# A change to a kernel

A Trainium2 kernel in raw Bass. Each change is traced through the code before it is run; then its result is given, and at the end why.

## The inputs

The reference program's inputs, by name, type and shape:

~~~text
x: float32 [32, 112, 256]
ctx_768: float32 [32, 375, 192]
L0_xattn_Wq: float32 [256, 1024]
L0_xattn_Wkv: float32 [192, 2048]
L0_xattn_Wproj: float32 [1024, 256]
L0_xattn_bproj: float32 [256]
L0_ffn_gate_w: float32 [256, 8]
L0_ffn_gate_up_w: float32 [8, 256, 1024]
L0_ffn_down_w: float32 [8, 512, 256]
~~~

## The kernel

This version passes the check below. Parts that the changes do not touch are left out, as marked.

~~~python
from contextlib import ExitStack
import numpy as np
import concourse.bass as bass
from concourse import mybir
from concourse.alu_op_type import AluOpType as ALU
F32 = mybir.dt.float32
F32R = mybir.dt.float32r
BF16 = mybir.dt.bfloat16
I32 = mybir.dt.int32
U32 = mybir.dt.uint32
ACT = mybir.ActivationFunctionType
AX = mybir.AxisListType
B, LQ, C = 32, 112, 256
LKV, CTX = 375, 192
H, DK = 16, 64
HD = H * DK
P = 128
NP = B // 2
KT, KR = 3, LKV // 3
LKE = LKV + 1
NJ = HD // P
HB = H // 2
CT = CTX - P
EPS = 1e-5
SCALE = DK ** -0.5
E, FF = 8, 512
TOK = B * LQ
CAP = TOK // P * P
# ... lines 29 to 34 stand in the diff
    out = []
    if step == 0 and odd:
        out += [("xT", 0), ("xT", 1)]
    if step % 2 == 1:
        out.append(("K", step // 2))
        if odd:
            out.append(("q", step // 2))
    if step in (2, 4, 6):
        out.append(("V", (1, step // 2 - 1)))
    if step in (10, 12, 14):
        out.append(("V", (0, step // 2 - 5)))
    if step == 8:
        out += [("yT", 0), ("yT", 1)]
    return [(odd, step, kind, a) for kind, a in out]
# ... lines 49 to 55 left out
class Ahead:
    def __init__(self, i):
        self.items = START if i is None else LAST if isinstance(i, int) and i == NP - 1 else PAIR
        k = 0 if i is None else i
        base = 0 if i is None else 1
        self.first = i is None
# ... lines 62 to 65 left out
    def at(self, odd, step):
# ... lines 67 to 83 left out
def known(v):
    return isinstance(v, int)
def there(v, end):
    return not known(v) or 0 <= v < end
def over_pairs(eng, body, first=1, end=NP - 1, tail=True):
    for i in range(first):
        body(i)
    with eng.Fori(first, end) as i:
        body(i)
    for i in range(end, NP):
# ... lines 94 to 107 stand in the diff
    return t[b] if known(b) else t[bass.ds(b, 1)].rearrange("o q c -> (o q) c")
def attention_and_experts(nc, x, ctx_in, Wq, Wkv, Wproj, bproj, gate_w, gate_up_w, down_w, out):
    x2_dram = nc.dram_tensor("x2_scratch", [B, LQ, C], F32).ap()
    bins = nc.dram_tensor("bins", [E * STRIDE + IDLE * P, C], F32).ap()
    y_dram = nc.dram_tensor("expert_rows", [NT * P, C], F32).ap()
    with ExitStack() as stack:
        base = (nc.sbuf_base + 63) // 64 * 64
        size = (nc.sbuf_usable_end - base) // 64 * 64 - 64
        stack.enter_context(nc.sbuf_tensor("arena", [P, size // 4], F32))
        place = {"at": base + 64}
        def sb(name, shape, dt):
            bytes_ = int(np.prod(shape[1:])) * (2 if dt == BF16 else 4)
            t = nc.alloc_sbuf_tensor_at(name, shape, dt, offset=place["at"])
            place["at"] += (bytes_ + 31) // 32 * 32
            assert place["at"] <= base + size, name
# ... lines 123 to 129 stand in the diff
        iota_e = sb("iota_e", [P, E], F32)
        le_mask = sb("le_mask", [P, E, E], F32)
        iota_tile = sb("iota_tile", [P, CAP // P], F32)
        iota_t = sb("iota_t", [P, NT], F32)
        iota_p = sb("iota_p", [P, E], F32)
        zero = sb("zero", [P, C], F32)
        running = sb("running", [P, E], F32)
        choice = sb("choice", [LQ, B, 2], F32)
        rank = sb("rank", [LQ, B, 2], F32)
# ... lines 139 to 147 stand in the diff
        WkvH = sb("WkvH", [P, 2 * HD], F32R)
        WkvL = sb("WkvL", [P, 2 * HD], F32R)
        WkvT = sb("WkvT", [P, 2 * HD], F32R)
        WkvU = sb("WkvU", [CT, 2 * HD], F32R)
        WpH = sb("WpH", [P, NJ, C], F32R)
        WpL = sb("WpL", [P, NJ, C], F32R)
        gw = sb("gw", [P, 2, E], F32)
        bias = sb("bias", [LQ, C], F32)
# ... lines 156 to 182 left out
        hn = sb("hn", [LQ, 2, C], F32)
# ... lines 184 to 195 left out
        bin_at = sb("bin_at", [LQ, E], F32)
        picked = sb("picked", [LQ, 2, E], F32)
        rank2 = sb("rank2", [LQ, 2], F32)
# ... lines 199 to 214 stand in the diff
        t_ee = sb("t_ee", [P, E, E], F32)
        cum = sb("cum", [P, E], F32)
        cum_ex = sb("cum_ex", [P, E], F32)
        t_te = sb("t_te", [P, NT, E], F32)
        t_tc = sb("t_tc", [P, NT, E], F32)
        e_of = sb("e_of", [P, NT], F32)
        prev = sb("prev", [P, NT], F32)
        within = sb("within", [P, NT], F32)
# ... lines 223 to 233 stand in the diff
        down_ps = banks[6:8]
        raw_in = [sem(f"raw_in{k}") for k in range(2)]
        small_in = sem("small_in")
        consts = sem("consts")
        passed = sem("passed")
        w_hi, w_lo = sem("w_hi"), sem("w_lo")
# ... lines 240 to 251 left out
        proj_made, x2_done, x2_out = sem("proj_made"), sem("x2_done"), [sem("x2_out0"), sem("x2_out1")]
# ... lines 253 to 256 left out
        logits_made, top_neg, gates_done = sem("logits_made"), sem("top_neg"), sem("gates_done")
        top_done, topi_done, topf_done = sem("top_done"), sem("topi_done"), sem("topf_done")
        onehot_done, chosen_done = sem("onehot_done"), sem("chosen_done")
        counts_made, binat_done, running_done = sem("counts_made"), sem("binat_done"), sem("running_done")
        picked_done, rank_done, row_done = sem("picked_done"), sem("rank_done"), sem("row_done")
        tsum_done, tinv_done = sem("tsum_done"), sem("tinv_done")
        kept = sem("kept")
# ... lines 264 to 283 stand in the diff
        def _(sp):
            def load_y(b, slot):
                rows = ctx_in[b:b + 1] if known(b) else ctx_in[bass.ds(b, 1)]
                rows = rows.rearrange("o (k p) c -> p (o k) c", p=KR)
                sp.dma_start(y_sb[:, slot, :, 0:CTX], rows).then_inc(y_in[slot], 16)
                sp.dma_start(y_sb[:, slot, :, CTX:2 * P], rows[:, :, P:CTX]).then_inc(y_in[slot], 16)
            def load_x(pair):
                rows = x[bass.ds(2 * pair, 2)] if not known(pair) else x[2 * pair:2 * pair + 2]
                sp.dma_start(x_sb[:], rows.rearrange("b q c -> q b c")).then_inc(x_in, 16)
            sp.sem_inc(x2_out[1], 16)
            load_y(0, 0)
            sp.dma_start(raw[:, 0, :], Wkv[0:P, :]).then_inc(raw_in[0], 16)
            load_x(0)
            sp.dma_start(raw[0:CT, 1, :], Wkv[P:CTX, :]).then_inc(raw_in[1], 16)
            sp.dma_start(raw[CT:P, 1, :], Wkv[P:CTX, :]).then_inc(raw_in[1], 16)
            load_y(1, 1)
            sp.dma_start(gw[:], gate_w.rearrange("(k p) e -> p k e", p=P)).then_inc(small_in, 16)
            sp.dma_start(bias[:], bproj.rearrange("(o c) -> o c", o=1).to_broadcast([LQ, C])).then_inc(small_in, 16)
            sp.wait_ge(w_lo, 1)
            sp.dma_start(raw[:, 0, :], Wq.rearrange("(k p) n -> p k n", p=P)).then_inc(raw_in[0], 16)
            sp.wait_ge(w_lo, 2)
            sp.dma_start(raw[:, 1, :], Wproj.rearrange("(k p) n -> p k n", p=P)).then_inc(raw_in[1], 16)
# ... lines 306 to 312 left out
            sp.wait_ge(consts, 1)
            for k in range(IDLE):
                r = E * STRIDE + k * P
# ... lines 316 to 321 stand in the diff
                        if not known(b) or b >= 2:
                            sp.wait_ge(xb_done, b - 1)
                        sp.dma_start(x_res[:, odd, :], dram_at(x, b)).then_inc(xres_in[odd], 16)
                    if there(b - 1, B):
                        sp.wait_ge(x2_done, b)
                        sp.dma_start(dram_at(x2_dram, b - 1), x2[:, 1 - odd, :]).then_inc(x2_out[1 - odd], 16)
                    if not known(i) or i + 2 < NP:
                        sp.wait_ge(made, a.made(a.find(odd, "yT", 1)))
                        load_y(b + 4, odd)
                    if odd and (not known(i) or i + 2 < NP):
                        sp.wait_ge(xn_done, 2 * (i + 2))
                        load_x(i + 2)
            over_pairs(sp, pair, 1, NP - 2)
            sp.wait_ge(plan, N_PLAN)
            sp.wait_ge(counts_made, B)
            sp.wait_ge(gates_done, B)
            sp.wait_ge(x2_out[0], 16 * NP)
# ... lines 339 to 385 stand in the diff
            pool.memset(ident[:], 0.0).then_inc(consts, 1)
            pool.memset(before[:], 1.0).then_inc(consts, 1)
            pool.memset(ones[:], 1.0).then_inc(consts, 1)
# ... lines 389 to 394 stand in the diff
                      allow_small_or_imprecise_dtypes=True).then_inc(consts, 1)
            pool.iota(iota_tile[:], [[P, CAP // P]], base=0, channel_multiplier=0,
                      allow_small_or_imprecise_dtypes=True).then_inc(consts, 1)
            pool.iota(iota_t[:], [[1, NT]], base=0, channel_multiplier=0,
                      allow_small_or_imprecise_dtypes=True).then_inc(consts, 1)
            pool.iota(iota_p[:], [[STRIDE, E]], base=0, channel_multiplier=1,
                      allow_small_or_imprecise_dtypes=True).then_inc(consts, 1)
            pool.wait_ge(consts, N_CONSTS - 3)
            pool.affine_select(out=ident[:], in_=ident[:], compare_op=ALU.not_equal, fill=1.0, base=0,
                               pattern=[[-1, P]], channel_multiplier=1).then_inc(consts, 1)
            pool.affine_select(out=before[:], in_=before[:], compare_op=ALU.is_gt, fill=0.0, base=0,
                               pattern=[[1, LQ]], channel_multiplier=-1).then_inc(consts, 1)
            pool.affine_select(out=le_mask[:], in_=le_mask[:], compare_op=ALU.is_ge, fill=0.0, base=0,
                               pattern=[[1, E], [-1, E]], channel_multiplier=0).then_inc(consts, 1)
            def norm_x(pair):
# ... lines 410 to 419 left out
                for r in range(2):
                    pool.tensor_scalar(xn[:, r, :], x_sb[:, r, :], mv1[:, r, 0:1], std1[:, r, 1:2],
                                       ALU.subtract, ALU.mult).then_inc(xn_done, 1)
            norm_x(0)
            def scatter(b, slot):
                pool.wait_ge(row_done, b + 1)
                pool.sem_inc(passed, 1)
# ... lines 427 to 432 stand in the diff
                    if there(b, B):
                        pool.wait_ge(xres_in[odd], 16 * (i + 1))
                        if known(b) and b == 0:
# ... lines 436 to 441 left out
                    if there(b - 1, B):
# ... lines 443 to 447 left out
                        if not known(b) or b >= 3:
                            pool.wait_ge(scattered[1 - odd], 32 * (i - 1 + odd))
                        pool.wait_ge(rs2, b)
                        pool.sem_inc(passed, 1)
                        pool.tensor_scalar(hn[:, 1 - odd, :], x2[:, 1 - odd, :], mv2[:, 0:1], std2[:, 1:2],
# ... lines 453 to 491 stand in the diff
                act.wait_ge(raw_in[slot], 16 * loads)
                nc.scalar.mul(dst, raw[:, slot, :], scale).then_inc(w_hi, 1)
            def evacuate(a, k):
                odd, step, kind, arg = a.items[k]
                src = A_ps[a.bank(k)]
                act.wait_ge(made, a.made(k))
                if kind == "V":
                    half, t = arg
                    nc.scalar.copy(V[:, t, half * 512:half * 512 + 512], src[0:KR, :]).then_inc(v_done, 1)
                elif kind == "K":
                    nc.scalar.copy(K_h[:, arg, :], src[:, 0:LKE]).then_inc(hi_done, 1)
                elif kind == "q":
                    nc.scalar.copy(q_h[:, arg, :], src[:, 0:2 * LQ]).then_inc(hi_done, 1)
                elif kind == "yT":
                    slot = 0 if step < 0 else odd
                    dst = (yA_h if arg == 0 else yB)[:, slot, 0:LKV]
                    nc.scalar.copy(dst, src[:, 0:LKV]).then_inc(hi_done, 1)
                else:
                    nc.scalar.copy(xT_h[:, :, arg * LQ:arg * LQ + LQ],
                                   src[:, 0:2 * LQ].rearrange("p (k q) -> p k q", k=2)).then_inc(hi_done, 1)
# ... lines 512 to 522 left out
            def pair(i):
                a = Ahead(i) if there(i, NP) else None
                for odd in (0, 1):
                    b = 2 * i + odd
                    for s in range(H):
# ... lines 528 to 537 left out
                        if s % 2 == 1 and there(g - 1, B * H):
# ... lines 539 to 541 left out
                            nc.scalar.copy(probT[:, 0, :], PT_ps[0][0:KR, 0:KT * LQ]).then_inc(probT_even, 1)
                        if s in (3, 11) and there(b - (s == 3), B):
                            half = s == 3
                            n = 2 * (b - half) + half
                            act.wait_ge(OT_made, n + 1)
                            nc.scalar.copy(OT_h[:, 4 * half:4 * half + 4, :].rearrange("p j q -> p (j q)"),
                                           C_ps[:, 0:4 * LQ]).then_inc(OT_hi, 1)
                        if s == 13 and there(b - 1, B):
                            act.wait_ge(top_neg, b)
                            nc.scalar.activation(gates[:], C_ps[0:LQ, 0:E], ACT.Exp,
# ... lines 552 to 575 stand in the diff
                dve.wait_ge(x_in, 16 * (pair + 1))
                if not known(pair) or pair > 0:
                    dve.wait_ge(xn_done, 2 * pair)
# ... lines 579 to 584 left out
            def low_part(a, k):
                odd, step, kind, arg = a.items[k]
                if kind == "V":
                    return
                src = A_ps[a.bank(k)]
# ... lines 590 to 594 left out
                elif kind == "yT":
                    slot = 0 if step < 0 else odd
# ... lines 597 to 603 left out
                nc.vector.tensor_tensor(lo, ps, hi.bitcast(F32), ALU.subtract).then_inc(lo_done, 1)
# ... lines 605 to 609 left out
            nc.vector.tensor_tensor(WkvL[:], raw[:, 0, :], WkvH[:].bitcast(F32), ALU.subtract).then_inc(w_lo, 1)
            dve.wait_ge(w_hi, 2)
            nc.vector.tensor_tensor(WkvU[:], raw[0:CT, 1, :], WkvT[0:CT, :].bitcast(F32), ALU.subtract).then_inc(w_lo, 1)
# ... lines 613 to 615 left out
            nc.vector.scalar_tensor_tensor(WqL[:].rearrange("p k n -> p (k n)"), raw[:, 0, :], SCALE,
                                           WqH[:].rearrange("p k n -> p (k n)").bitcast(F32),
                                           ALU.mult, ALU.subtract).then_inc(w_lo, 1)
# ... lines 619 to 621 left out
            nc.vector.tensor_tensor(WpL[:].rearrange("p k n -> p (k n)"), raw[:, 1, :],
                                    WpH[:].rearrange("p k n -> p (k n)").bitcast(F32), ALU.subtract).then_inc(w_lo, 1)
            def normalise(n, k):
# ... lines 625 to 628 left out
                nc.vector.tensor_tensor(O_sb[:, k * 512:k * 512 + 512].rearrange("p (h d) -> p h d", h=HB),
                                        O_ps[0:LQ, :].rearrange("p (h d) -> p h d", h=HB),
                                        inv_sum[:].unsqueeze(2).to_broadcast([LQ, HB, DK]),
                                        ALU.mult).then_inc(O_done, 1)
            def residual(i, b, slot):
                dve.wait_ge(proj_made, b + 1)
                dve.wait_ge(xb_done, b + 1)
                if not known(b) or b >= 2:
                    dve.wait_ge(x2_out[slot], 16 * i)
                nc.vector.tensor_tensor(x2[:, slot, :], C_ps[0:LQ, 0:C], x_bias[:, slot, :], ALU.add).then_inc(x2_done, 1)
                dve.wait_ge(x2_done, b + 1)
                nc.vector.bn_stats(stat2[:], x2[:, slot, :]).then_inc(st2, 1)
# ... lines 641 to 643 left out
            def choose(b):
                dve.wait_ge(gates_done, b + 1)
# ... lines 646 to 664 left out
            def assign(b, slot):
# ... lines 666 to 669 left out
                nc.vector.tensor_tensor(picked[:], onehot[:], bin_at[:].unsqueeze(1).to_broadcast([LQ, 2, E]),
                                        ALU.mult).then_inc(picked_done, 1)
# ... lines 672 to 674 left out
                nc.vector.scalar_tensor_tensor(bin_row[:, slot, :], top_f[:], float(STRIDE), rank2[:],
                                               ALU.mult, ALU.add).then_inc(row_done, 1)
                nc.vector.tensor_copy(row_at(rank, b), rank2[:]).then_inc(kept, 1)
                nc.vector.tensor_copy(row_at(choice, b), top_f[:]).then_inc(kept, 1)
            def pair(i):
                a = Ahead(i) if there(i, NP) else None
                for odd in (0, 1):
                    b = 2 * i + odd
                    for s in range(H):
# ... lines 684 to 699 left out
                        if s in (3, 11) and there(b - (s == 3), B):
                            half = int(s == 3)
                            dve.wait_ge(OT_hi, 2 * (b - half) + half + 1)
                            nc.vector.tensor_tensor(OT_l[:, 4 * half:4 * half + 4, :].rearrange("p j q -> p (j q)"),
                                                    C_ps[:, 0:4 * LQ],
                                                    OT_h[:, 4 * half:4 * half + 4, :].rearrange("p j q -> p (j q)").bitcast(F32),
                                                    ALU.subtract).then_inc(OT_lo, 1)
# ... lines 707 to 726 left out
            def step(ins):
                done[0] += 1
                ins.then_inc(plan, 1)
                dve.wait_ge(plan, done[0])
            dve.wait_ge(running_done, B)
            dve.wait_ge(kept, 3 * B)
            step(nc.vector.tensor_tensor(pad_row[:], iota_p[:], running[:], ALU.add))
            step(nc.vector.tensor_tensor(t_cmp[:], running[:].unsqueeze(2).to_broadcast([P, E, CAP // P]),
                                         iota_tile[:].unsqueeze(1).to_broadcast([P, E, CAP // P]), ALU.is_gt))
            step(nc.vector.tensor_reduce(n_tiles[:], t_cmp[:], AX.X, ALU.add))
            step(nc.vector.tensor_tensor(t_ee[:], n_tiles[:].unsqueeze(1).to_broadcast([P, E, E]), le_mask[:], ALU.mult))
            step(nc.vector.tensor_reduce(cum[:], t_ee[:], AX.X, ALU.add))
            step(nc.vector.tensor_tensor(cum_ex[:], cum[:], n_tiles[:], ALU.subtract))
            step(nc.vector.tensor_tensor(t_te[:], cum[:].unsqueeze(1).to_broadcast([P, NT, E]),
                                         iota_t[:].unsqueeze(2).to_broadcast([P, NT, E]), ALU.is_le))
            step(nc.vector.tensor_reduce(e_of[:], t_te[:], AX.X, ALU.add))
            step(nc.vector.tensor_tensor(t_tc[:], t_te[:], cum[:].unsqueeze(1).to_broadcast([P, NT, E]), ALU.mult))
            step(nc.vector.tensor_reduce(prev[:], t_tc[:], AX.X, ALU.max))
# ... lines 745 to 751 stand in the diff
            step(nc.vector.tensor_tensor(t_bc[:], t_be[:], cum_ex[0:LQ, :].unsqueeze(1).to_broadcast([LQ, 2 * B, E]), ALU.mult))
            step(nc.vector.tensor_reduce(first_tile[:], t_bc[:], AX.X, ALU.add))
# ... lines 754 to 778 stand in the diff
                    nc.vector.scalar_tensor_tensor(g_sum[:, s, :], g_rows[:, s, 0, :], w[:, 0:1], g_x[:, s, :],
                                                   ALU.mult, ALU.add).then_inc(gsum_done, 1)
                    dve.wait_ge(gsum_done, b + 1)
                    if not known(i) or i > 0:
# ... lines 783 to 791 stand in the diff
            def split_product(dst, pairs):
                todo = [(w, m) for wh, wl, mh, ml in pairs for w, m in ((wh, mh), (wh, ml), (wl, mh))]
                for n, (w, m) in enumerate(todo):
                    last = mm(dst, w, m, start=n == 0, stop=n == len(todo) - 1)
                return last
            def make(a, k, pair):
                odd, step, kind, arg = a.items[k]
                dst = A_ps[a.bank(k)]
                if not a.first or k >= 2:
# ... lines 801 to 807 left out
                slot = 1 - odd
                if kind == "yT":
                    slot = 0 if step < 0 else odd
                    pe.wait_ge(y_in[slot], 32 * (1 if a.first else pair + 2))
                    for t in range(KT):
                        last = nc.tensor.transpose(dst[:, t * KR:t * KR + KR], y_sb[:, slot, t, arg * P:arg * P + P],
                                                   ident[0:KR, 0:KR])
                elif kind == "xT":
                    pe.wait_ge(xn_done, 2 * (0 if a.first else pair + 1) + arg + 1)
                    for t in range(2):
                        last = nc.tensor.transpose(dst[:, t * LQ:t * LQ + LQ], xn[:, arg, t * P:t * P + P],
                                                   ident[0:LQ, 0:LQ])
                elif kind == "K":
# ... lines 821 to 823 left out
                    last = product_ctx(dst[:, 0:LKE], c, slot, slice(0, LKE), True)
                elif kind == "q":
                    if arg == 0:
                        pe.wait_ge(lo_done, a.split(a.find(1, "xT", 1)))
                        if a.first:
                            pe.wait_ge(w_lo, 3)
                    c = slice(arg * P, arg * P + P)
                    last = split_product(dst[:, 0:2 * LQ], [(WqH[:, t, c], WqL[:, t, c], xT_h[:, t, :], xT_l[:, t, :])
                                                            for t in range(2)])
                else:
                    half, t = arg
                    if half:
                        slot = odd
                    c = slice(HD + half * 512, HD + half * 512 + 512)
                    last = product_ctx(dst[0:KR, :], c, slot, slice(t * KR, t * KR + KR), False)
                last.then_inc(made, 1)
            def product_ctx(dst, c, slot, rows, weights_stay):
# ... lines 841 to 843 left out
                for n, (w, y) in enumerate(todo):
                    last = mm(dst, w if weights_stay else y, y if weights_stay else w,
# ... lines 846 to 853 left out
            pe.wait_ge(consts, N_CONSTS)
            a = Ahead(None)
            for k in range(len(a.items)):
                if k == 4:
                    pe.wait_ge(w_lo, 2)
                make(a, k, None)
            def scores(a, i, odd, s, g):
# ... lines 861 to 868 left out
                rows = slice(r * DK, r * DK + DK)
# ... lines 870 to 872 left out
            def turn_prob(i, odd, s, g):
# ... lines 874 to 877 left out
                for t in range(KT):
                    last = nc.tensor.transpose(PT_ps[k][0:KR, t * LQ:t * LQ + LQ],
                                               prob[:, k, t * KR:t * KR + KR], ident[0:LQ, 0:LQ])
                last.then_inc(probT_made, 1)
            def weigh(a, i, odd, s, g):
# ... lines 883 to 893 left out
                for t in range(KT):
                    last = mm(O_ps[0:LQ, head % HB * DK:head % HB * DK + DK], probT[:, k, t * LQ:t * LQ + LQ],
                              V[:, t, head * DK:head * DK + DK], start=t == 0, stop=t == KT - 1)
                last.then_inc(pv_made, 1)
            def turn_O(half):
                for j in range(4):
                    last = nc.tensor.transpose(C_ps[:, j * LQ:j * LQ + LQ],
                                               O_sb[:, (4 * half + j) * P:(4 * half + j) * P + P], ident[0:LQ, 0:LQ])
                last.then_inc(OT_made, 1)
            def after_attention(b, s, odd):
                if s == 1 and there(b - 2, B):
                    pe.wait_ge(chosen_done, b - 1)
                    pe.wait_ge(gates_done, b - 1)
                    mm(C_ps[0:LQ, 0:E], before[:], chosen[:], start=True, stop=True)
                    mm(C_ps[:, E:2 * E], ones[:], chosen[:], start=True, stop=True).then_inc(counts_made, 1)
# ... lines 909 to 913 left out
                if s == 5 and there(b - 1, B):
                    pe.wait_ge(OT_lo, 2 * b)
                    if known(b) and b == 1:
                        pe.wait_ge(w_lo, 4)
                    split_product(C_ps[0:LQ, 0:C], [(OT_h[:, j, :], OT_l[:, j, :], WpH[:, j, :], WpL[:, j, :])
                                                    for j in range(NJ)]).then_inc(proj_made, 1)
                if s == 8 and there(b - 1, B):
                    pe.wait_ge(x2_done, b)
                    pe.wait_ge(hn_done, b)
                    for t in range(2):
                        last = nc.tensor.transpose(C_ps[:, t * LQ:t * LQ + LQ], hn[:, 1 - odd, t * P:t * P + P],
                                                   ident[0:LQ, 0:LQ])
                    last.then_inc(hnT_made, 1)
# ... lines 927 to 931 left out
                if s == 13 and there(b - 1, B):
# ... lines 933 to 937 left out
                    for t in range(2):
                        last = mm(C_ps[0:LQ, 0:E], hnT[:, t, :], gw[:, t, :], start=t == 0, stop=t == 1)
                    last.then_inc(logits_made, 1)
            def pair(i):
                a = Ahead(i) if there(i, NP) else None
                for odd in (0, 1):
                    b = 2 * i + odd
                    for s in range(H):
# ... lines 946 to 948 left out
                        for k in (a.at(odd, s) if a else ()):
# ... lines 950 to 952 left out
                        after_attention(b, s, odd)
                        if there(g - 2, B * H):
                            weigh(a, i, odd, s, g - 2)
# ... lines 956 to 1008 stand in the diff
    from concourse import bacc
    from concourse.bass_utils import run_bass_kernel_spmd
    nc = bacc.Bacc("TRN2", target_bir_lowering=False, num_devices=1)
# ... lines 1012 to 1016 left out
    out = nc.dram_tensor("out", (B, LQ, C), F32, kind="ExternalOutput").ap()
# ... lines 1018 to 1020 left out
~~~

## The check

Each version is built for the chip and then run in the instruction-level simulator with its race detector on. The run must end, and the outputs must be finite and agree with the reference within bounds. A version can fail by a data race, a semaphore race, a deadlock, NaN or inf, wrong values, a read of memory that it has not written, or a refusal by the build. The simulator fills memory that was never written with NaN and refuses most reads of bytes that still belong to an earlier tile.

## Change 1, to the kernel above

~~~diff
--- before.py
+++ after.py
@@ -29,6 +29,7 @@
 assert CAP == TOK
 STRIDE = CAP + P
 NT = (2 * TOK + E * (P - 1)) // P
+assert NT % 4 == 3
 IDLE = NT - 2 * TOK // P
 FJ = FF // P
 def ahead(odd, step):
@@ -94,14 +95,11 @@
         body(i)
     if tail:
         body(NP)
-def over_tiles(eng, body):
-    for t in range(4):
-        body(t // 2, t, t % 2)
-    with eng.Fori(2, NT // 2) as i:
-        for k in range(2):
-            body(i, 2 * i + k, k)
-    body(NT // 2, NT - 1, 0)
-    body(NT // 2, NT, 1)
+def over_tiles(body_of, eng):
+    body_of(0)
+    with eng.Fori(1, NT // 4) as i:
+        body_of(i)
+    body_of(NT // 4)
 def row_at(t, b):
     return t[:, b, :] if known(b) else t[:, bass.ds(b, 1), :].rearrange("p o k -> p (o k)")
 def dram_at(t, b):
@@ -123,7 +121,6 @@
             return t
         def sem(name):
             return stack.enter_context(nc.semaphore(name))
-        raw = sb("raw", [P, 2, 2048], F32)
         ident = sb("ident", [P, P], F32)
         before = sb("before", [LQ, LQ], BF16)
         ones = sb("ones", [LQ, P], BF16)
@@ -139,9 +136,11 @@
         share = sb("share", [LQ, B, 2], F32)
         row_of = sb("row_of", [LQ, B, 2], I32)
         tile_row = sb("tile_row", [P, NT], I32)
-        tile_expert = sb("tile_expert", [P, NT], I32)
-        row_now = sb("row_now", [LQ, 2, 2], I32)
+        tile_expert = sb("tile_expert", [P, NT + 5], I32)
+        row_now = sb("row_now", [LQ, 4, 2], I32)
         pad_row = sb("pad_row", [P, E], I32)
+        wgu_at = place["at"]
+        raw = sb("raw", [P, 2, 2 * 2 * FF], F32)
         shared_from = place["at"]
         WqH = sb("WqH", [P, 2, HD], F32R)
         WqL = sb("WqL", [P, 2, HD], F32R)
@@ -199,16 +198,25 @@
         bin_row = sb("bin_row", [LQ, 2, 2], I32)
         top_sum = sb("top_sum", [LQ, 1], F32)
         inv_top = sb("inv_top", [LQ, 1], F32)
-        place["at"] = shared_from
-        Wd = sb("Wd", [P, E, FJ, C], F32)
+        part1_end = place["at"]
+        wd_at = base + size - E * FJ * C * 4
+        early = -(-(part1_end - wd_at) // (FJ * C * 4))
+        place["at"] = wgu_at
         Wgu = sb("Wgu", [P, E, 2, 2, 2 * FF], F32R)
-        h_in = sb("h_in", [P, 2, C], F32)
-        hT_h = sb("hT_h", [P, 2, P], F32R)
-        hT_l = sb("hT_l", [P, 2, P], F32R)
+        h_in = sb("h_in", [P, 4, C], F32)
+        hT_h = sb("hT_h", [P, 2, 2, P], F32R)
+        hT_l = sb("hT_l", [P, 2, 2, P], F32R)
         silu = sb("silu", [P, FF], F32)
         hid = sb("hid", [P, FF], F32)
         hidT = sb("hidT", [P, FJ, P], F32)
         y_out = sb("y_out", [P, 2, C], F32)
+        g_rows = sb("g_rows", [LQ, 4, 2, C], F32)
+        g_x = sb("g_x", [LQ, 4, C], F32)
+        g_sum = sb("g_sum", [LQ, 4, C], F32)
+        g_out = sb("g_out", [LQ, 4, C], F32)
+        assert place["at"] <= wd_at
+        place["at"] = wd_at
+        Wd = sb("Wd", [P, E, FJ, C], F32)
         place["at"] = shared_from
         t_cmp = sb("t_cmp", [P, E, CAP // P], F32)
         n_tiles = sb("n_tiles", [P, E], F32)
@@ -223,11 +231,6 @@
         t_be = sb("t_be", [LQ, 2 * B, E], F32)
         t_bc = sb("t_bc", [LQ, 2 * B, E], F32)
         first_tile = sb("first_tile", [LQ, 2 * B], F32)
-        place["at"] = shared_from
-        g_rows = sb("g_rows", [LQ, 2, 2, C], F32)
-        g_x = sb("g_x", [LQ, 2, C], F32)
-        g_sum = sb("g_sum", [LQ, 2, C], F32)
-        g_out = sb("g_out", [LQ, 2, C], F32)
         banks = [stack.enter_context(nc.psum_tensor(f"bank{k}", [P, 512], F32)) for k in range(8)]
         S_ps, PT_ps, A_ps, O_ps, C_ps = banks[0:2], banks[2:4], banks[4:6], banks[6], banks[7]
         gate_ps, up_ps, hT_ps, hidT_ps = banks[0:2], banks[2:4], banks[4], banks[5]
@@ -264,20 +267,20 @@
         scattered = [sem("scattered0"), sem("scattered1")]
         idle_out, pads_out = sem("idle_out"), sem("pads_out")
         plan = sem("plan")
-        wd_in = sem("wd_in")
-        wgu_raw = [sem("wgu_raw0"), sem("wgu_raw1")]
+        wd_early, wd_in = sem("wd_early"), sem("wd_in")
+        wgu_raw = [sem(f"wgu_raw{e}") for e in range(E)]
         wgu_hi, wgu_lo = sem("wgu_hi"), sem("wgu_lo")
-        h_in_ld = [sem("h_in0"), sem("h_in1")]
+        h_in_ld = [sem(f"h_in{k}") for k in range(4)]
         hT_made, hT_hi, hT_lo = sem("hT_made"), sem("hT_hi"), sem("hT_lo")
         gate_made, up_made, silu_done, hid_done = sem("gate_made"), sem("up_made"), sem("silu_done"), sem("hid_done")
         hidT_made, hidT_done, down_made, y_done = sem("hidT_made"), sem("hidT_done"), sem("down_made"), sem("y_done")
         y_store = [sem("y_store0"), sem("y_store1")]
-        g_in = [sem("g_in0"), sem("g_in1")]
-        gx_in = [sem("gx_in0"), sem("gx_in1")]
+        g_in = [sem(f"g_in{k}") for k in range(4)]
+        gx_in = [sem(f"gx_in{k}") for k in range(4)]
         row_ready = sem("row_ready")
         gsum_done, gout_done = sem("gsum_done"), sem("gout_done")
-        out_store = [sem("out_store0"), sem("out_store1")]
-        N_CONSTS = 17
+        out_store = [sem(f"out_store{k}") for k in range(4)]
+        N_CONSTS = 18
         N_PLAN = 18
         block = stack.enter_context(nc.Block())
         @block.sync
@@ -316,6 +319,12 @@
                 sp.dma_start(bins[r:r + P, :], zero[:]).then_inc(idle_out, 16)
             def pair(i):
                 a = Ahead(i)
+                if known(i) and i == NP - 2:
+                    sp.wait_ge(w_lo, 4)
+                    sp.dma_start(Wgu[:, 0, 1].bitcast(F32),
+                                 gate_up_w[0].rearrange("(k p) n -> p k n", p=P)).then_inc(wgu_raw[0], 16)
+                    sp.dma_start(Wd[:, early:E].rearrange("p e k n -> p (e k) n"),
+                                 down_w[early:E].rearrange("e (k p) n -> p (e k) n", p=P)).then_inc(wd_early, 16)
                 for odd in (0, 1):
                     b = 2 * i + odd
                     if there(b, B):
@@ -339,47 +348,42 @@
             sp.wait_ge(x2_out[1], 16 * NP + 16)
             sp.wait_ge(scattered[0], 32 * NP)
             sp.wait_ge(scattered[1], 32 * NP)
-            for e in range(E):
-                if e >= 2:
-                    sp.wait_ge(wgu_lo, e - 1)
-                sp.dma_start(raw[:, e % 2, :].rearrange("p (k n) -> p k n", k=2),
-                             gate_up_w[e].rearrange("(k p) n -> p k n", p=P)).then_inc(wgu_raw[e % 2], 16)
-                sp.dma_start(Wd[:, e], down_w[e].rearrange("(k p) n -> p k n", p=P)).then_inc(wd_in, 16)
-                if e == 0:
-                    sp.wait_ge(pads_out, 16 * E)
-                    sp.wait_ge(idle_out, 16 * IDLE)
+            sp.wait_ge(pads_out, 16 * E)
+            sp.wait_ge(idle_out, 16 * IDLE)
             def load_rows(t, slot):
                 r = sp.value_load(tile_row[0:1, t:t + 1] if known(t) else tile_row[0:1, bass.ds(t, 1)],
                                   min_val=0, max_val=E * STRIDE + (IDLE - 1) * P)
                 sp.dma_start(h_in[:, slot, :], bins[bass.ds(r, P), :]).then_inc(h_in_ld[slot], 16)
-            load_rows(0, 0)
-            def tile(i, t, k):
-                if there(t + 1, NT):
-                    if not known(t) or t >= 1:
-                        sp.wait_ge(hT_made, t)
-                    load_rows(t + 1, 1 - k)
-                if there(t - 1, NT):
-                    sp.wait_ge(y_done, t)
-                    rows = y_dram[(t - 1) * P:t * P, :] if known(t) else y_dram[bass.ds(t * P - P, P), :]
-                    sp.dma_start(rows, y_out[:, 1 - k, :]).then_inc(y_store[1 - k], 16)
-            over_tiles(sp, tile)
-            for k in range(2):
-                sp.wait_ge(y_store[k], 16 * ((NT + 1 - k) // 2))
-            def last_pair(i):
-                for k in range(2):
-                    b = 2 * i + k
-                    if not known(i) or i > 0:
-                        sp.wait_ge(gsum_done, b - 1)
-                    sp.dma_start(g_x[:, k, :], dram_at(x2_dram, b)).then_inc(gx_in[k], 16)
-                for k in range(2):
-                    b = 2 * i + k
+            def load_x2(b, slot):
+                sp.dma_start(g_x[:, slot, :], dram_at(x2_dram, b)).then_inc(gx_in[slot], 16)
+            for t in range(3):
+                load_rows(t, t)
+            for b in range(4):
+                load_x2(b, b)
+            def four_tiles(i):
+                for k in range(4):
+                    t = 4 * i + k
+                    if there(t + 3, NT):
+                        if not known(t) or t >= 1:
+                            sp.wait_ge(hT_made, t)
+                        load_rows(t + 3, (k + 3) % 4)
+                    if there(t - 1, NT):
+                        sp.wait_ge(y_done, t)
+                        rows = y_dram[(t - 1) * P:t * P, :] if known(t) else y_dram[bass.ds(t * P - P, P), :]
+                        sp.dma_start(rows, y_out[:, (k + 1) % 2, :]).then_inc(y_store[(k + 1) % 2], 16)
+            over_tiles(four_tiles, sp)
+            def last_four(i):
+                for k in range(4):
+                    b = 4 * i + k
                     sp.wait_ge(gout_done, b + 1)
                     sp.dma_start(dram_at(out, b), g_out[:, k, :]).then_inc(out_store[k], 16)
-            last_pair(0)
-            with sp.Fori(1, NP) as i:
-                last_pair(i)
-            for k in range(2):
-                sp.wait_ge(out_store[k], 16 * NP)
+                    if not known(i) or i < B // 4 - 1:
+                        load_x2(b + 4, k)
+            with sp.Fori(0, B // 4 - 1) as i:
+                last_four(i)
+            last_four(B // 4 - 1)
+            for k in range(4):
+                sp.wait_ge(out_store[k], 16 * (B // 4))
         @block.gpsimd
         def _(pool):
             pool.memset(zero[:], 0.0).then_inc(consts, 1)
@@ -389,6 +393,7 @@
             pool.memset(le_mask[:], 1.0).then_inc(consts, 1)
             pool.memset(minus_half[:], -0.5).then_inc(consts, 1)
             pool.memset(running[:], 0.0).then_inc(consts, 1)
+            pool.memset(tile_expert[:], 0).then_inc(consts, 1)
             for t in (yA_h, yA_l, yB):
                 pool.memset(t[:, :, LKV:LKE].bitcast(F32), 0.0).then_inc(consts, 1)
             pool.iota(iota_e[:], [[1, E]], base=0, channel_multiplier=0,
@@ -427,6 +432,12 @@
                 for k in range(2):
                     pool.indirect_dma_start(bins, bass.IndirectOffsetOnAxis(ap=bin_row[:, slot, k:k + 1], axis=0),
                                             hn[:, slot, :], None).then_inc(scattered[slot], 16)
+            def split_expert(e):
+                pool.wait_ge(wgu_raw[e], 16)
+                pool.tensor_copy(Wgu[:, e, 0], Wgu[:, e, 1].bitcast(F32)).then_inc(wgu_hi, 1)
+                pool.wait_ge(wgu_hi, e + 1)
+                pool.tensor_tensor(Wgu[:, e, 1], Wgu[:, e, 1].bitcast(F32), Wgu[:, e, 0].bitcast(F32),
+                                   ALU.subtract).then_inc(wgu_lo, 1)
             def pair(i):
                 for odd in (0, 1):
                     b = 2 * i + odd
@@ -453,39 +464,32 @@
                                            ALU.subtract, ALU.mult).then_inc(hn_done, 1)
                     if not odd and (not known(i) or i + 1 < NP):
                         norm_x(i + 1)
+                    if known(i) and i == NP - 1 and not odd:
+                        split_expert(0)
             over_pairs(pool, pair, 2)
             pool.wait_ge(plan, 1)
             for e in range(E):
                 pool.indirect_dma_start(bins, bass.IndirectOffsetOnAxis(ap=pad_row[:, e:e + 1], axis=0),
                                         zero[:], None).then_inc(pads_out, 16)
-            pool.wait_ge(plan, N_PLAN)
-            pool.wait_ge(counts_made, B)
-            pool.wait_ge(gates_done, B)
-            for k in range(2):
-                pool.wait_ge(scattered[k], 32 * NP)
-            for e in range(E):
-                pool.wait_ge(wgu_raw[e % 2], 16 * (e // 2 + 1))
-                src = raw[:, e % 2, :].rearrange("p (k n) -> p k n", k=2)
-                pool.tensor_copy(Wgu[:, e, 0], src).then_inc(wgu_hi, 1)
-                pool.wait_ge(wgu_hi, e + 1)
-                pool.tensor_tensor(Wgu[:, e, 1], src, Wgu[:, e, 0].bitcast(F32), ALU.subtract).then_inc(wgu_lo, 1)
+            for e in range(1, E):
+                split_expert(e)
             for k in range(2):
                 pool.wait_ge(y_store[k], 16 * ((NT + 1 - k) // 2))
-            def last_pair(i):
-                for s in range(2):
-                    b = 2 * i + s
+            def last_four(i):
+                for s in range(4):
+                    b = 4 * i + s
                     if not known(i) or i > 0:
                         pool.wait_ge(g_in[s], 32 * i)
-                        pool.wait_ge(gout_done, b - 1)
+                        pool.wait_ge(gout_done, b - 3)
                     pool.tensor_copy(row_now[:, s, :], row_at(row_of, b)).then_inc(row_ready, 1)
                     pool.wait_ge(row_ready, b + 1)
                     pool.sem_inc(passed, 1)
                     for k in range(2):
                         pool.indirect_dma_start(g_rows[:, s, k, :], None, y_dram,
                                                 bass.IndirectOffsetOnAxis(ap=row_now[:, s, k:k + 1], axis=0)).then_inc(g_in[s], 16)
-            last_pair(0)
-            with pool.Fori(1, NP) as i:
-                last_pair(i)
+            last_four(0)
+            with pool.Fori(1, B // 4) as i:
+                last_four(i)
         @block.scalar
         def _(act):
             def hi_of_weight(dst, slot, loads, scale=1.0):
@@ -552,24 +556,36 @@
                                                  bias=neg_top[:, 0:1]).then_inc(gates_done, 1)
             over_pairs(act, pair)
             act.wait_ge(plan, N_PLAN)
-            def hi_of_rows(t):
+            act.wait_ge(counts_made, B)
+            act.wait_ge(x2_out[0], 16 * NP)
+            act.wait_ge(x2_out[1], 16 * NP + 16)
+            act.wait_ge(scattered[0], 32 * NP)
+            act.wait_ge(scattered[1], 32 * NP)
+            act.dma_start(Wd[:, 0:early].rearrange("p e k n -> p (e k) n"),
+                          down_w[0:early].rearrange("e (k p) n -> p (e k) n", p=P)).then_inc(wd_in, 16)
+            for e in range(1, E):
+                act.dma_start(Wgu[:, e, 1].bitcast(F32),
+                              gate_up_w[e].rearrange("(k p) n -> p k n", p=P)).then_inc(wgu_raw[e], 16)
+            def hi_of_rows(t, slot):
                 act.wait_ge(hT_made, t + 1)
-                nc.scalar.copy(hT_h[:].rearrange("p k n -> p (k n)"), hT_ps[:, 0:2 * P]).then_inc(hT_hi, 1)
-            hi_of_rows(0)
-            def tile(i, t, k):
-                if there(t, NT):
-                    act.wait_ge(gate_made, t + 1)
-                    if not known(t) or t >= 1:
-                        act.wait_ge(hid_done, t)
-                    nc.scalar.activation(silu[:], gate_ps[k][:], ACT.Silu).then_inc(silu_done, 1)
-                if there(t + 1, NT):
-                    hi_of_rows(t + 1)
-                if there(t - 1, NT):
-                    act.wait_ge(down_made, t)
-                    if not known(t) or t >= 3:
-                        act.wait_ge(y_store[1 - k], 16 * (i - 1 + k))
-                    nc.scalar.copy(y_out[:, 1 - k, :], down_ps[1 - k][:, 0:C]).then_inc(y_done, 1)
-            over_tiles(act, tile)
+                nc.scalar.copy(hT_h[:, slot].rearrange("p k n -> p (k n)"), hT_ps[:, 0:2 * P]).then_inc(hT_hi, 1)
+            hi_of_rows(0, 0)
+            def four_tiles(i):
+                for k in range(4):
+                    t = 4 * i + k
+                    if there(t, NT):
+                        act.wait_ge(gate_made, t + 1)
+                        if not known(t) or t >= 1:
+                            act.wait_ge(hid_done, t)
+                        nc.scalar.activation(silu[:], gate_ps[k % 2][:], ACT.Silu).then_inc(silu_done, 1)
+                    if there(t + 1, NT):
+                        hi_of_rows(t + 1, (k + 1) % 2)
+                    if there(t - 1, NT):
+                        act.wait_ge(down_made, t)
+                        if not known(t) or t >= 3:
+                            act.wait_ge(y_store[(k + 1) % 2], 16 * (2 * i + (k - 1) // 2))
+                        nc.scalar.copy(y_out[:, (k + 1) % 2, :], down_ps[(k + 1) % 2][:, 0:C]).then_inc(y_done, 1)
+            over_tiles(four_tiles, act)
         @block.vector
         def _(dve):
             def norm_x(pair):
@@ -745,7 +761,7 @@
             step(nc.vector.tensor_tensor(within[:], iota_t[:], prev[:], ALU.subtract))
             step(nc.vector.tensor_scalar(within[:], within[:], float(P), None, ALU.mult))
             step(nc.vector.scalar_tensor_tensor(tile_row[:], e_of[:], float(STRIDE), within[:], ALU.mult, ALU.add))
-            step(nc.vector.tensor_scalar(tile_expert[:], e_of[:], float(E - 1), None, ALU.min))
+            step(nc.vector.tensor_scalar(tile_expert[:, 1:NT + 1], e_of[:], float(E - 1), None, ALU.min))
             choices = choice[:].rearrange("p b k -> p (b k)")
             step(nc.vector.tensor_tensor(t_be[:], choices.unsqueeze(2).to_broadcast([LQ, 2 * B, E]),
                                          iota_e[0:LQ, :].unsqueeze(1).to_broadcast([LQ, 2 * B, E]), ALU.is_equal))
@@ -754,25 +770,28 @@
             step(nc.vector.scalar_tensor_tensor(row_of[:].rearrange("p b k -> p (b k)"), first_tile[:], float(P),
                                                 rank[:].rearrange("p b k -> p (b k)"), ALU.mult, ALU.add))
             assert done[0] == N_PLAN
-            def lo_of_rows(t):
+            def lo_of_rows(t, slot):
                 dve.wait_ge(hT_hi, t + 1)
-                nc.vector.tensor_tensor(hT_l[:].rearrange("p k n -> p (k n)"), hT_ps[:, 0:2 * P],
-                                        hT_h[:].rearrange("p k n -> p (k n)").bitcast(F32), ALU.subtract).then_inc(hT_lo, 1)
-            lo_of_rows(0)
-            def tile(i, t, k):
-                if there(t - 1, NT):
-                    dve.wait_ge(hidT_made, t)
-                    nc.vector.tensor_copy(hidT[:].rearrange("p j n -> p (j n)"), hidT_ps[:]).then_inc(hidT_done, 1)
-                if there(t, NT):
-                    dve.wait_ge(silu_done, t + 1)
-                    dve.wait_ge(up_made, t + 1)
-                    nc.vector.tensor_tensor(hid[:], up_ps[k][:], silu[:], ALU.mult).then_inc(hid_done, 1)
-                if there(t + 1, NT):
-                    lo_of_rows(t + 1)
-            over_tiles(dve, tile)
-            def last_pair(i):
-                for s in range(2):
-                    b = 2 * i + s
+                nc.vector.tensor_tensor(hT_l[:, slot].rearrange("p k n -> p (k n)"), hT_ps[:, 0:2 * P],
+                                        hT_h[:, slot].rearrange("p k n -> p (k n)").bitcast(F32),
+                                        ALU.subtract).then_inc(hT_lo, 1)
+            lo_of_rows(0, 0)
+            def four_tiles(i):
+                for k in range(4):
+                    t = 4 * i + k
+                    if there(t - 1, NT):
+                        dve.wait_ge(hidT_made, t)
+                        nc.vector.tensor_copy(hidT[:].rearrange("p j n -> p (j n)"), hidT_ps[:]).then_inc(hidT_done, 1)
+                    if there(t + 1, NT):
+                        lo_of_rows(t + 1, (k + 1) % 2)
+                    if there(t, NT):
+                        dve.wait_ge(silu_done, t + 1)
+                        dve.wait_ge(up_made, t + 1)
+                        nc.vector.tensor_tensor(hid[:], up_ps[k % 2][:], silu[:], ALU.mult).then_inc(hid_done, 1)
+            over_tiles(four_tiles, dve)
+            def last_four(i):
+                for s in range(4):
+                    b = 4 * i + s
                     dve.wait_ge(gx_in[s], 16 * (i + 1))
                     dve.wait_ge(g_in[s], 32 * (i + 1))
                     w = row_at(share, b)
@@ -783,9 +802,9 @@
                         dve.wait_ge(out_store[s], 16 * i)
                     nc.vector.scalar_tensor_tensor(g_out[:, s, :], g_rows[:, s, 1, :], w[:, 1:2], g_sum[:, s, :],
                                                    ALU.mult, ALU.add).then_inc(gout_done, 1)
-            last_pair(0)
-            with dve.Fori(1, NP) as i:
-                last_pair(i)
+            last_four(0)
+            with dve.Fori(1, B // 4) as i:
+                last_four(i)
         @block.tensor
         def _(pe):
             mm = nc.tensor.matmul
@@ -956,53 +975,57 @@
             over_pairs(pe, pair)
             pe.wait_ge(plan, N_PLAN)
             pe.wait_ge(running_done, B)
-            def turn_rows(i, t, k):
-                pe.wait_ge(h_in_ld[k], 16 * (i + 1))
-                if not known(t) or t >= 1:
-                    pe.wait_ge(hT_lo, t)
+            def turn_rows(i, t, slot):
+                pe.wait_ge(h_in_ld[slot], 16 * (i + 1))
                 for j in range(2):
-                    last = nc.tensor.transpose(hT_ps[:, j * P:j * P + P], h_in[:, k, j * P:j * P + P], ident[:])
+                    last = nc.tensor.transpose(hT_ps[:, j * P:j * P + P], h_in[:, slot, j * P:j * P + P], ident[:])
                 last.then_inc(hT_made, 1)
-            def expert_of(t):
-                return pe.value_load(tile_expert[0:1, t:t + 1] if known(t) else tile_expert[0:1, bass.ds(t, 1)],
-                                     min_val=0, max_val=E - 1)
-            def hidden(dst, e, half):
+            def experts_from(i, first, n):
+                c = 4 * i + first + 1
+                return nc.values_load_multi_w_load_instructions(
+                    tile_expert[0:1, c:c + n] if known(i) else tile_expert[0:1, bass.ds(c, n)],
+                    engines=(mybir.EngineType.PE,), min_val=0, max_val=E - 1)[1]
+            def hidden(dst, e, slot, half):
                 c = slice(half * FF, half * FF + FF)
-                return split_product(dst, [(hT_h[:, j, :], hT_l[:, j, :], Wgu[:, e, 0, j, c], Wgu[:, e, 1, j, c])
+                return split_product(dst, [(hT_h[:, slot, j, :], hT_l[:, slot, j, :], Wgu[:, e, 0, j, c], Wgu[:, e, 1, j, c])
                                            for j in range(2)])
             turn_rows(0, 0, 0)
-            def tile(i, t, k):
-                if there(t, NT):
-                    e = expert_of(t)
-                    pe.wait_ge(hT_lo, t + 1)
-                    pe.wait_ge(wgu_lo, e + 1)
-                    if not known(t) or t >= 2:
-                        pe.wait_ge(silu_done, t - 1)
-                    hidden(gate_ps[k][:], e, 0).then_inc(gate_made, 1)
-                if there(t - 1, NT):
-                    pe.wait_ge(hid_done, t)
-                    if not known(t) or t >= 2:
-                        pe.wait_ge(hidT_done, t - 1)
-                    for j in range(FJ):
-                        last = nc.tensor.transpose(hidT_ps[:, j * P:j * P + P], hid[:, j * P:j * P + P], ident[:])
-                    last.then_inc(hidT_made, 1)
-                if there(t, NT):
-                    if not known(t) or t >= 2:
-                        pe.wait_ge(hid_done, t - 1)
-                    hidden(up_ps[k][:], e, 1).then_inc(up_made, 1)
-                if there(t + 1, NT):
-                    turn_rows(i + k, t + 1, 1 - k)
-                if there(t - 1, NT):
-                    e = expert_of(t - 1)
-                    pe.wait_ge(hidT_done, t)
-                    if known(t) and t == 1:
-                        pe.wait_ge(wd_in, 16 * E)
-                    if not known(t) or t >= 3:
-                        pe.wait_ge(y_done, t - 2)
-                    for j in range(FJ):
-                        last = mm(down_ps[1 - k][:, 0:C], hidT[:, j, :], Wd[:, e, j, :], start=j == 0, stop=j == FJ - 1)
-                    last.then_inc(down_made, 1)
-            over_tiles(pe, tile)
+            def four_tiles(i):
+                experts = experts_from(i, -1, 4) + experts_from(i, 3, 1)
+                for k in range(4):
+                    t = 4 * i + k
+                    if there(t, NT):
+                        e = experts[k + 1]
+                        pe.wait_ge(hT_lo, t + 1)
+                        pe.wait_ge(wgu_lo, e + 1)
+                        if not known(t) or t >= 2:
+                            pe.wait_ge(silu_done, t - 1)
+                        hidden(gate_ps[k % 2][:], e, k % 2, 0).then_inc(gate_made, 1)
+                    if there(t - 1, NT):
+                        pe.wait_ge(hid_done, t)
+                        if not known(t) or t >= 2:
+                            pe.wait_ge(hidT_done, t - 1)
+                        for j in range(FJ):
+                            last = nc.tensor.transpose(hidT_ps[:, j * P:j * P + P], hid[:, j * P:j * P + P], ident[:])
+                        last.then_inc(hidT_made, 1)
+                    if there(t + 1, NT):
+                        turn_rows(i if k < 3 else i + 1, t + 1, (k + 1) % 4)
+                    if there(t, NT):
+                        if not known(t) or t >= 2:
+                            pe.wait_ge(hid_done, t - 1)
+                        hidden(up_ps[k % 2][:], e, k % 2, 1).then_inc(up_made, 1)
+                    if there(t - 1, NT):
+                        pe.wait_ge(hidT_done, t)
+                        if known(t) and t == 1:
+                            pe.wait_ge(wd_early, 16)
+                            pe.wait_ge(wd_in, 16)
+                        if not known(t) or t >= 3:
+                            pe.wait_ge(y_done, t - 2)
+                        for j in range(FJ):
+                            last = mm(down_ps[(k + 1) % 2][:, 0:C], hidT[:, j, :], Wd[:, experts[k], j, :],
+                                      start=j == 0, stop=j == FJ - 1)
+                        last.then_inc(down_made, 1)
+            over_tiles(four_tiles, pe)
 _INS = ["x", "ctx_768", "L0_xattn_Wq", "L0_xattn_Wkv", "L0_xattn_Wproj", "L0_xattn_bproj",
         "L0_ffn_gate_w", "L0_ffn_gate_up_w", "L0_ffn_down_w"]
 def kernel(**inputs):
~~~

### Trace

1. Hunks in order.
 - `assert NT % 4 == 3`.
 - `over_tiles` now walks groups of four tiles.
 - `raw` moves from the front to `wgu_at`.
 - `tile_expert` gets 5 more columns; `row_now` gets 4 slots.
 - Phase 2 layout: `Wgu` at `wgu_at`, `Wd` at the arena end, `h_in` and all `g_*` with 4 slots, `hT_h`/`hT_l` with 2.
 - Semaphores: `wd_early`, 8 `wgu_raw`, 4 each of `h_in_ld`, `g_in`, `gx_in`, `out_store`; `N_CONSTS` 18.
 - SP: early loads at pair 14, row loads three ahead, `load_x2`, `last_four`.
 - Pool: new memset, `split_expert`, fewer waits, `last_four`.
 - ACT: issues the weight DMAs; two-slot `hi_of_rows`.
 - DVE: shifted `tile_expert` write; `lo_of_rows` before `hid`.
 - PE: multi-register expert load; `turn_rows` loses `hT_lo`.

2. Constants. TOK = 3584 = CAP, STRIDE = 3712, NT = 8184 // 128 = 63, 63 % 4 = 3, IDLE = 7. `over_tiles` runs i = 0, 1..14, 15, so t = 0..63; t = 63 only serves the `t - 1` parts. The assert holds.

3. `consts`. Memsets: zero, ident, before, ones, le_mask, minus_half, running, tile_expert are 8, plus 3 for the y tensors is 11; four iotas give 15. `N_CONSTS - 3` is 15, and three selects give 18. `zero` stays first for SP's wait of 1. Counts agree.

4. Space. `Wgu` takes 8*2*2*1024*4 = 131072 bytes. h_in 4096, hT_h and hT_l 4096, silu, hid, hidT and y_out 8192, g_rows 8192, and g_x, g_sum and g_out 12288 make 36864. `Wd` is 32768. The persistent tensors: ident, before, ones 992; iota_e, le_mask, iota_tile, iota_t, iota_p 704; zero and running 1056; choice, rank, share, row_of, tile_row 1280; tile_expert 288; row_now and pad_row 64; together 4384, plus 64. The total is 205152. The Trainium skill gives about 208 KiB = 212992 usable, so the assert has over 7 KiB less the base offset. It fits unless the unseen `nc.sbuf_base` is large.

5. Does the early `Wgu[:, 0, 1]` load hit live data? `raw` is 16384 bytes at `wgu_at`; `Wgu[:, 0]` is 16384 bytes at the same address. So `Wgu[:, 0, 0]` is raw slot 0 and `Wgu[:, 0, 1]` is raw slot 1. SP waits `w_lo` 4, which is the `WpL` subtraction, the last printed reader of slot 1; slot 0's last reader is increment 3. The ACT copies precede these through `w_hi`. Pool writes slot 0 only after `wgu_raw[0]`, which follows the same wait. Closed on printed lines.

6. Does `Wd[:, early:E]` hit part 1? Each expert is 4096 bytes and `early` is rounded up from `part1_end - wd_at`, so its first byte is at or beyond `part1_end`. The plan tensors at `shared_from` take about 10 KiB, far below. Part 1 fits in the arena, so early is at most 8; its exact value depends on omitted sizes. DRAM `(e k)` merges: the e step 131072 is 4 times the k step 32768.

7. Is pair 14 reached with an int? SP uses `over_pairs(sp, pair, 1, NP - 2)`: 0, Fori 1..13, 14, 15, 16. Yes, once. Pool's Fori ends at 15, so pair 15 is known, and `split_expert(0)` runs once, after the even row. Its input was queued by SP a pair earlier, with nothing in between needing Pool's pair 15. The in-place subtraction waits for `wgu_hi`, as Pool needs between its instructions.

8. Is the ACT overwrite of part 1 ordered? ACT waits plan 18, counts_made 32, both x2_out totals and both scattered totals. The dropped `gates_done` is ACT's own increment: DVE's `choose` waits for it, then `kept` and the plan follow, so plan 18 implies it. PE's last part-1 work is the counts matmul for b = 31, covered by `counts_made`. Plan temporaries lie inside `Wgu[:, 1]`, and they are dead at plan 18. Pool dropped its plan wait, but `split_expert(1)` waits `wgu_raw[1]`, issued behind plan 18; `row_of` is read later still. Closed.

9. Can weights and PE loads disagree? `wgu_lo` rises in expert order, so `e + 1` means expert e is done. `wd_early` and `wd_in` each reach 16 from one DMA; PE waits for both at t = 1, before the first down product.

10. `tile_expert` indices. DVE writes columns 1..63, so tile t sits in column t + 1. At i = 0 columns 0..3 and 4 load; at i = 15, 60..63 and 64. Columns 0 and 64 hold the memset zero, ordered by PE's `consts` wait. `experts[k + 1]` is tile t and `experts[k]` is tile t - 1. The width 68 is not exceeded. Whether five live registers suit the builder's helper is not decided by the printed lines.

11. `h_in`. Tiles 0..2 are prefilled; at t, SP loads t + 3 into slot (t + 3) % 4 after `hT_made` t, meaning tile t - 1, that slot's last user, is turned. At t = 0 slot 3 is fresh. PE waits 16*(i + 1), or i + 2 when k = 3: tile 4 needs slot 0 at 32, and it is the second load. The last load is tile 62, at t = 59.

12. Is the removed `hT_lo` wait missed? PE waits `hT_lo, t + 1` before gate(t), ahead of `turn_rows(t + 1)`, so both readers of `hT_ps` for tile t are done. The removed wait only repeated this one. `hT_h` slot (t + 1) % 2 was last read by up(t - 1), issued before `turn_rows(t + 1)`. The skill says matmuls complete in program order, so `hT_made` t + 2 covers it; the DVE write follows `hT_hi`.

13. Cycle check for the new DVE order at t. `lo(t + 1)` needs ACT's hi(t + 1), behind silu(t), which needs gate(t) and `hid_done` t, both earlier. PE turns t + 1 after the hid(t - 1) transposes and before up(t), and needs nothing from DVE's tile t. Then hid(t) needs up(t), which needs `hid_done` t - 1. down(t - 1) needs the hidT copy, the first DVE action. No cycle; t = 0 works with `lo_of_rows(0, 0)`.

14. Banks. gate(t) waits silu(t - 2), up(t) waits hid(t - 2), down(t - 1) waits the evacuation of t - 3, and hidT_ps waits the copy of t - 2. Each reuse is covered.

15. `y_out` waits, 2*i + (k - 1) // 2: t = 3 gives 1 (tile 0); t = 4 gives 1 (tile 1); t = 5 gives 2 (tiles 0, 2); t = 6 gives 2; t = 7 gives 3. All match the store counts. The final waits are 32 and 31 stores, which are 16*((64 - k) // 2).

16. Last phase. B // 4 = 8. SP loads rows 0..3 first, then b + 4 for i = 0..6, up to 31, after `gout_done` b + 1, so `g_x` and `g_sum` are free. Pool reuses a slot after `g_in` 32*i and `gout_done` b - 3 (row b - 4). DVE waits `out_store` 16*i. `g_rows` reads follow both y_store totals. The final out_store is 128 per slot. One transfer or gather pair is in flight per semaphore, as the skill asks.

17. Weighing. No fault stands. The riskiest access is the early load into `raw`'s bytes and the top of the arena, closed by `sp.wait_ge(w_lo, 4)` and the rounded-up `early`. What remains is the builder's view of the multi-value load and the unseen part-1 lines. The forecast is that the version passes.

Verdict before the run: it passes the check (chance of passing: 83 in 100).

### Result

The version passed the check.

## Why change 1 passed

A near version read memory that it had not written, or went out of bounds:

~~~text
RuntimeError: Attempt to read data for sbuf tensor Wgu_124 (id: 82) accessed memory that's potentially conflicting with
  - raw_67 (line 118, 
~~~

From that version to this one:

~~~diff
--- before.py
+++ after.py
@@ -322,5 +322,5 @@
                 if known(i) and i == NP - 2:
                     sp.wait_ge(w_lo, 4)
-                    sp.dma_start(raw[:, 1, :].rearrange("p (k n) -> p k n", k=2),
+                    sp.dma_start(Wgu[:, 0, 1].bitcast(F32),
                                  gate_up_w[0].rearrange("(k p) n -> p k n", p=P)).then_inc(wgu_raw[0], 16)
                     sp.dma_start(Wd[:, early:E].rearrange("p e k n -> p (e k) n"),
~~~

The weak place is the hand-over of `raw`'s bytes to `Wgu`. `Wgu` is allocated at `wgu_at`, where `raw` also starts. `raw` slot 1 and `Wgu[:, 0, 1]` are the same 8192 bytes per partition, starting 8192 bytes in.

Two things must hold. By time, `sp.wait_ge(w_lo, 4)` puts the load behind the `WpL` subtraction, the last printed reader of slot 1. By name, the load must write through the tensor that Pool later reads. `sp.dma_start(Wgu[:, 0, 1].bitcast(F32), ...)` does so, and `split_expert(0)` reads `Wgu[:, 0, 1].bitcast(F32)` after `wgu_raw[0]`.

The near version differs only in the destination, `raw[:, 1, :].rearrange(...)`. Its address, byte count, data and semaphore match, yet the simulator refused a read of `Wgu` as conflicting with `raw`. The message does not name the instruction; the `tensor_copy` in `split_expert(0)` is likely. The rule, shown by the message together with the stated check, is that bytes belong to the tensor that last wrote them. The bytes coincide, so the near version's fault looks like one of the checker only; not run on a chip.

`Wd[:, early:E]` is safe by address: rounding `early` up keeps its start at or beyond `part1_end`.

The trace in hindsight. Step 5 decided it: it found the shared bytes and the `w_lo` 4 wait, both right. It settled the order only. It did not ask under which name the bytes are written before Pool reads them, which is what the near version's run turns on, and step 17 repeats that omission. The recounts hold: 205152 bytes, 15 and 18 `consts`, columns 0 to 64, `y_out` waits 1, 1, 2, 2, 3. The pass settles the doubts over the unseen `nc.sbuf_base` in step 4, the value of `early` in step 6 and the five-value load in step 10, for the build and simulator. Steps 4, 5, 6, 8 and 10 rested partly on left-out lines or on the builder.

To carry over. When a load is moved early into bytes that two tensors allocated by hand share, check both that the old tensor's last reader is waited for and that the load writes through the same tensor its consumer reads; equal addresses do not satisfy this simulator.
